# A change to a kernel

A Trainium2 kernel in raw Bass. Each change is traced through the code before it is run; then its result is given, and at the end why.

## The inputs

From the reference program:

~~~python
kernel_name = 'mk_decoder_preln_d1_seqx_r4_4d487b'
~~~

The reference program's inputs, by name, type and shape:

~~~text
x: float32 [8, 256, 256]
ctx_1024: float32 [8, 256, 256]
itok_SxS2_0_2016: int32 [256, 256]
L0_attn_Wq: float32 [256, 256]
L0_attn_Wk: float32 [256, 256]
L0_attn_Wv: float32 [256, 256]
L0_attn_Wo: float32 [256, 256]
L0_attn_gw: float32 [1, 16]
L0_attn_sw: float32 [1, 16]
L0_xattn_igate_w: float32 [8, 768]
L0_xattn_igate_b: float32 [8]
L0_xattn_fgate_w: float32 [8, 768]
L0_xattn_fgate_b: float32 [8]
L0_xattn_rpe: float32 [2017, 256]
L0_xattn_ln_w: float32 [256]
L0_xattn_ln_b: float32 [256]
L0_ffn_rn_g: float32 [256]
L0_ffn_rn_b: float32 [256]
L0_ffn_router_w: float32 [8, 256]
L0_ffn_router_b: float32 [8]
L0_ffn_ln_g: float32 [8, 256]
L0_ffn_ln_b: float32 [8, 256]
L0_ffn_w1: float32 [8, 256, 1024]
L0_ffn_b1: float32 [8, 1024]
L0_ffn_w2: float32 [8, 1024, 256]
L0_ffn_b2: float32 [8, 256]
~~~

## The kernel

This version passes the check below. Parts that the changes do not touch are left out, as marked.

~~~python
from contextlib import ExitStack
import numpy as np
import concourse.bass as bass
from concourse import mybir
from concourse.bass import ds
F32 = mybir.dt.float32
I32 = mybir.dt.int32
ALU = mybir.AluOpType
ACT = mybir.ActivationFunctionType
AX = mybir.AxisListType.X
P = 128
B, S, D = 8, 256, 256
T = B * S // P
HA, DA = 16, 16
HX, DX = 8, 32
E, I = 8, 1024
KC = D // P
HC = HA // KC
XC = HX // KC
# ... lines 20 to 29 left out
NRING = 24
# ... lines 31 to 61 left out
class Chain:
    def __init__(self, eng, sem, base=0):
        self.eng, self.sem, self.n, self.base = eng, sem, 0, base
    def __call__(self, ins):
        self.n += 1
        ins.then_inc(self.sem, 1)
        self.eng.wait_ge(self.sem, self.base + self.n)
def build(nc, x_d, ctx_d, ctxr_d, idx_d, cst_d, wqT_d, wkT_d, wvT_d, woT_d, wk_d, gw_d, sw_d, wg_d, gb_d,
          rpe_d, lnw_d, lnb_d, rng_d, rnb_d, rw_d, rb_d, lg_d, lb_d, w1_d, b1_d, w2_d, b2_d, out_d):
    ctx = ExitStack()
    with ctx:
        phase = ExitStack()
        held = []
        def sem(name):
            h = phase.enter_context(nc.semaphore(name))
            held.append(h)
            return h
# ... lines 79 to 82 left out
        def next_phase():
            with nc.Block() as block:
                @block.sync
                def _(sp):
                    for h in held:
                        sp.sem_clear(h)
            held.clear()
            phase.close()
        def sems(name, n=2):
            return [sem(f"{name}{k}") for k in range(n)]
# ... lines 93 to 100 left out
        hm16 = cst[:, C_HM16:C_HM16 + HC]
        hm32 = cst[:, C_HM32:C_HM32 + XC]
        X = sb("X", [P, T, D])
        QT = sb("QT", [P, KC, B, S])
        KH = sb("KH", [P, (NBLK + 1) * HX * B])
        RING = sb("RING", [P, NRING * D])
# ... lines 107 to 109 left out
        PET = sb("PET", [P, 3, 512])
        GT = sb("GT", [P, 2, 2, HX, B])
        hopi = sb("hopi", [P, NBLK], I32)
        EX = sb("EX", [P, 2, HX * B])
        AT = sb("AT", [P, 2, HX * B])
        psum = [ctx.enter_context(nc.psum_tensor(f"ps{k}", [P, 512], F32)) for k in range(8)]
        slots = sb("slots", [P, 2 * T], I32)
        tile_e = sb("tile_e", [P, NT], I32)
        m_dram = nc.dram_tensor("run_max", [HX * B, S], F32).ap()
        rows_dram = nc.dram_tensor("slot_rows", [NT * P, ROW], F32).ap()
        class Carve:
            def __init__(self, t, size):
                self.t, self.at, self.size = t, 0, size
            def __call__(self, *shape):
                n = int(np.prod(shape))
                a = self.t[:, self.at:self.at + n]
                self.at += n
                assert self.at <= self.size, (self.at, self.size)
                names = [f"d{k}" for k in range(len(shape))]
                if len(shape) == 1:
                    return a
                kw = {k: s for k, s in zip(names, shape)}
                return a.rearrange(f"p ({' '.join(names)}) -> p {' '.join(names)}", **kw)
        def bank(k, *shape):
            n = int(np.prod(shape))
            a = psum[k][:, 0:n]
            if len(shape) == 1:
                return a
            names = [f"d{j}" for j in range(len(shape))]
            return a.rearrange(f"p ({' '.join(names)}) -> p {' '.join(names)}", **dict(zip(names, shape)))
        def passes(eng, step):
            with eng.Fori(0, B // 2 - 1) as i:
                step(i, False)
            step(B // 2 - 1, True)
        cu = Carve(U, U_W)
        ce = Carve(PET[:, :, :].rearrange("p a b -> p (a b)"), 3 * 512)
        wqT, wkT, woT = cu(KC, D), cu(KC, D), cu(KC, D)
        wvx = cu(KC, D + 2 * HA)
        wg6 = cu(6, 2 * HX)
        gbias = cu(2 * HX)
        gwc, swc, swb = cu(1), cu(1), cu(HC)
# ... lines 151 to 156 left out
        v2 = [[cu(HA, 2 * DA), cu(HA, 2 * DA)], [cu(HA, 2 * DA), ce(HA, 2 * DA)]]
        vx = [cu(2, D + 2 * HA) for _ in range(2)]
        am = [cu(2, 4, P) for _ in range(2)]
        sm = [cu(KC, P) for _ in range(2)]
        qblk = [cu(2, HC, P) for _ in range(2)]
# ... lines 162 to 169 left out
        eg = [cu(2, 2 * HA) for _ in range(2)]
        lgg = [cu(2, HA) for _ in range(2)]
        gc = [cu(2, HA) for _ in range(2)]
        coef = [cu(2, HA) for _ in range(2)]
        wkN = qblk[0][:, 0, 0:4, :].rearrange("p a (b c) -> p (a b c)", b=1).rearrange("p (k n) -> p k n", k=KC)
        sp_on = ctx.enter_context(nc.semaphore("sp_on"))
        gat = [ctx.enter_context(nc.semaphore(f"gathered{k}")) for k in range(NGS)]
        ld_idx, ld_cst, ld_x, ld_w = sem("ld_idx"), sem("ld_cst"), sem("ld_x"), sem("ld_w")
        w_ready, w_full = sem("w_ready"), sem("w_full")
        ch_v, ch_a = sem("ch_v"), sem("ch_a")
        mv_r, rstd_r, xn_r = sems("mv_r"), sems("rstd_r"), sems("xn_r")
        mv2_r, rstd2_r, q_r = sems("mv2_r"), sems("rstd2_r"), sems("q_r")
        eg_r, g_r, lg_r, gc_r, vp_r = sems("eg_r"), sems("g_r"), sems("lg_r"), sems("gc_r"), sems("vp_r")
        qb_r, av_d, att_r, cx_r, gct_r, lgx_r = sems("qb_r"), sems("av_d"), sems("att_r"), sems("cx_r"), sems("gct_r"), sems("lgx_r")
        T_full, T_cp, P_full, P_cp = sems("T_full"), sems("T_cp"), sems("P_full"), sems("P_cp")
# ... lines 185 to 188 left out
        def rows_of(n):
            if n < NFIRST or NFIRST + NRING <= n < NPRE + NRING:
                k = n if n < NFIRST else n - NRING
                return KH[:, k * D:(k + 1) * D]
            k = (n - NFIRST if n < NPRE else n - NPRE - NRING) % NRING
            return RING[:, k * D:(k + 1) * D]
# ... lines 195 to 201 left out
        with nc.Block() as block:
            @block.sync
            def _(sp):
                sp.dma_start(hopi[:, :], idx_d).then_inc(ld_idx, 16)
                prime(sp, T_cp, P_cp, S_cp, att_r)
                sp.dma_start(X[:, 0:4], x_d[0:2].rearrange("b (c p) d -> p (b c) d", p=P)).then_inc(ld_x, 16)
                sp.dma_start(cst[:, :], cst_d).then_inc(ld_cst, 16)
                for dst, src in ((wqT, wqT_d), (wkT, wkT_d), (wvx[:, :, 0:D], wvT_d), (woT, woT_d), (wkN, wk_d)):
                    sp.dma_start(dst, src.rearrange("(k p) n -> p k n", p=P)).then_inc(ld_w, 16)
                sp.dma_start(wg6, wg_d.rearrange("(k p) n -> p k n", p=P)).then_inc(ld_w, 16)
                sp.dma_start(gbias, gb_d.partition_broadcast(P)).then_inc(ld_w, 16)
                sp.dma_start(gwc, gw_d).then_inc(ld_w, 16)
                sp.dma_start(swc, sw_d).then_inc(ld_w, 16)
                sp.dma_start(X[:, 4:T], x_d[2:B].rearrange("b (c p) d -> p (b c) d", p=P)).then_inc(ld_x, 16)
                with sp.Fori(0, B // 2) as i:
                    for u in range(2):
                        sp.wait_ge(T_cp[u], TU * i + 1)
                        sp.sem_inc(sp_on, 1)
                        sp.dma_start(cx[u], ctx_d[ds(2 * i + u, 1)].rearrange("o (c p) d -> p (o c) d", p=P)) \
                            .then_inc(cx_r[u], 16)
            @block.gpsimd
            def _(pool):
                pool.wait_ge(ld_idx, 16)
                for n in range(NPRE + NRING):
                    gather(pool, n)
            @block.tensor
            def _(pe):
                pe.wait_ge(ld_w, 16 * 9)
                pe.wait_ge(ld_cst, 16)
                pe.wait_ge(w_ready, 1)
                for k in range(KC):
                    for o in range(KC):
                        mm = pe.matmul(bank(0, 512)[:, k * HA + o * HC:k * HA + (o + 1) * HC],
                                       wkN[:, o, k * P:(k + 1) * P], swb, start=True, stop=True)
                mm.then_inc(w_full, 1)
                pe.wait_ge(w_ready, 2)
# ... lines 238 to 242 left out
                with pe.Fori(0, B // 2) as i:
# ... lines 244 to 262 left out
                    def cum(u):
                        pe.wait_ge(lg_r[u], i + 1)
                        pe.wait_ge(P_cp[u], PU * i + P_CUM + 1)
                        o = bank(4 * u + 1, 2, HA)
# ... lines 267 to 269 left out
                    def state(u):
# ... lines 271 to 273 left out
                        for j in range(KC):
                            mm = pe.matmul(o[:, j, :], ktok[u][:, j * P:(j + 1) * P],
                                           packed(v2[u][0])[:, j * XC:(j + 1) * XC],
                                           start=True, stop=True)
                        mm.then_inc(P_full[u], 1)
                    def score(u, n):
# ... lines 280 to 284 left out
                        pe.matmul(bank(4 * u + 2, 512), kT[u][:, j, c * P:(c + 1) * P],
                                  qblk[u][:, n // 2 % 2, half:HC:2, :],
                                  start=True, stop=True).then_inc(S_full[u], 1)
                    def values(u, n):
# ... lines 289 to 297 left out
                        for hh in range(4):
                            mm = pe.matmul(o[32 * hh:32 * hh + 32], v2[u][c][:, j * HC + 2 * hh + half, :],
# ... lines 300 to 328 left out
                    def gates(u, part):
# ... lines 330 to 341 left out
                        if part == 1:
# ... lines 343 to 349 left out
                    both(p_tok, wvx, D + 2 * HA, 0, P_V0)
                    both(p_tok, wvx, D + 2 * HA, 1, P_V1)
# ... lines 352 to 366 left out
            def _(act):
                act.preload_act_table_set("natural_log_exp_and_others")
                def rs(i, u, ready, done, link):
                    act.wait_ge(ready[u], i + 1)
                    link(nc.scalar.activation(rstd[u], mv[u][:, :, 1], ACT.Ln, bias=eps_ap[:, 0:1]))
                    nc.scalar.activation(rstd[u], rstd[u], ACT.Exp, scale=-0.5).then_inc(done[u], 1)
# ... lines 373 to 376 left out
                def step(i, last):
                    link = Chain(act, ch_a, HEAD + i * CHAIN)
                    def t_copy(u, dsts, use):
                        act.wait_ge(T_full[u], TU * i + use + 1)
                        for dst in dsts:
                            ins = nc.scalar.activation(dst, bank(4 * u, KC, S), ACT.Copy)
                        ins.then_inc(T_cp[u], 1)
                    def p_copy(u, dst, shape, use):
                        act.wait_ge(P_full[u], PU * i + use + 1)
                        nc.scalar.activation(dst, bank(4 * u + 1, *shape), ACT.Copy).then_inc(P_cp[u], 1)
# ... lines 387 to 392 left out
                    for c in range(2):
                        for u in range(2):
                            p_copy(u, vx[u][:, c, :], (D + 2 * HA,), P_V0 + c)
                    for u in range(2):
                        act.wait_ge(P_cp[u], PU * i + P_V1 + 1 + 1)
                        nc.scalar.activation(eg[u], vx[u][:, :, D:D + 2 * HA], ACT.Exp, scale=-1.0).then_inc(eg_r[u], 1)
# ... lines 399 to 409 left out
                    for u in range(2):
                        act.wait_ge(S_full[u], SU * i + 6)
                        nc.scalar.activation(lgx[u], lgg[u].unsqueeze(3).to_broadcast([P, 2, HA, DA]), ACT.Copy)                             .then_inc(lgx_r[u], 1)
# ... lines 413 to 418 left out
                        rs(i, u, mv2_r, rstd2_r, link)
                    for u in range(2):
                        t_copy(u, [QT[:, :, ds(2 * i + u, 1), :].squeeze(2) if not last else QT[:, :, 2 * i + u, :], qT[u]], T_Q)
                    assert last or link.n == CHAIN
# ... lines 423 to 440 stand in the diff
                pads = [0]
                for u in range(2):
                    for c in range(2):
                        ins = nc.vector.memset(v2[u][c], 0.0)
                def stats(i, u, done, link):
                    t0 = 4 * i + 2 * u
                    spacer()
                    for c in range(2):
                        ins = nc.vector.bn_stats(st[u][:, c, :], X[:, ds(t0 + c, 1)].rearrange("p o d -> p (o d)"))
# ... lines 450 to 454 left out
                def norm(i, u, dst, ready, done):
                    dve.wait_ge(ready[u], i + 1)
                    t0 = 4 * i + 2 * u
                    for c in range(2):
                        ins = nc.vector.tensor_scalar(dst[u][:, c, :], X[:, ds(t0 + c, 1)].rearrange("p o d -> p (o d)"),
                                                      mv[u][:, c, 0:1], rstd[u][:, c:c + 1], ALU.subtract, ALU.mult)
                    ins.then_inc(done[u], 1)
                link = Chain(dve, ch_v, 1)
                dve.wait_ge(ld_x, 16)
                for u in range(2):
# ... lines 465 to 470 stand in the diff
                    link = Chain(dve, ch_v, HEAD + i * CHAIN)
                    def blocks(u, m):
                        c, j = m // 2, m % 2
                        if m == 0:
# ... lines 475 to 477 left out
                        q = qT[u][:, j, c * P:(c + 1) * P].unsqueeze(1).to_broadcast([P, HC, P])
                        nc.vector.tensor_tensor(qblk[u][:, m % 2], q, hm16.unsqueeze(2).to_broadcast([P, HC, P]),
                                                ALU.mult).then_inc(qb_r[u], 1)
# ... lines 481 to 483 left out
                    for u in range(2):
                        dve.wait_ge(eg_r[u], i + 1)
                        link(nc.vector.tensor_scalar(eg[u], eg[u], 1.0, None, ALU.add))
                        link(nc.vector.reciprocal(eg[u], eg[u]))
                        nc.vector.tensor_scalar(coef[u], eg[u][:, :, 0:HA], 1e-6, None, ALU.max).then_inc(g_r[u], 1)
                    def masked(u, n):
# ... lines 490 to 492 left out
                        nc.vector.tensor_tensor(am[u][:, n % 2], bank(4 * u + 2, 4, P),
                                                tri.unsqueeze(1).to_broadcast([P, 4, P]), ALU.mult) \
# ... lines 495 to 497 left out
                    for u in range(2):
                        dve.wait_ge(P_full[u], PU * i + P_CUM + 1)
                        ins = nc.vector.tensor_scalar(gc[u], bank(4 * u + 1, 2, HA), -30.0, 30.0, ALU.max, ALU.min)
                        ins.then_inc(P_cp[u], 1)
                        dve.wait_ge(lg_r[u], i + 1)
                        link(nc.vector.tensor_tensor(coef[u], vx[u][:, :, D + HA:D + 2 * HA], eg[u][:, :, HA:2 * HA],
                                                     ALU.mult))
                    for u in range(2):
                        dve.wait_ge(gc_r[u], i + 1)
                        link(nc.vector.tensor_scalar(gc[u], gc[u], 1e-6, None, ALU.add))
                        link(nc.vector.reciprocal(eg[u][:, :, 0:HA], gc[u]))
                        link(nc.vector.tensor_tensor(coef[u], coef[u], eg[u][:, :, 0:HA], ALU.mult))
                        for c in range(2):
                            ins = nc.vector.tensor_tensor(packed(v2[u][c]),
                                                          vx[u][:, c, 0:D].rearrange("p (a s e) -> p a s e", s=2, e=DA),
                                                          coef[u][:, c, :].rearrange("p (a s) -> p a s", s=2).unsqueeze(3)
                                                          .to_broadcast([P, HA // 2, 2, DA]), ALU.mult)
                        ins.then_inc(vp_r[u], 1)
                    for n in range(1, SU):
# ... lines 517 to 527 left out
                        if n == 1:
                            for u in range(2):
                                dve.wait_ge(P_full[u], PU * i + P_STATE + 1)
                                ins = nc.vector.tensor_tensor(sm[u], bank(4 * u + 1, KC, P),
                                                              blkm.unsqueeze(1).to_broadcast([P, KC, P]), ALU.mult)
# ... lines 533 to 537 left out
                    for u in range(2):
                        dve.wait_ge(gct_r[u], i + 1)
                        dve.wait_ge(av_d[u], SU * i + SU)
                        nc.vector.scalar_tensor_tensor(xnT[u], gcT[u], 1e-6, bank(4 * u + 3, KC, S), ALU.add, ALU.mult) \
                            .then_inc(att_r[u], 1)
                    for u in range(2):
                        dve.wait_ge(P_full[u], PU * i + P_OUT + 1)
                        xt = X[:, ds(4 * i + 2 * u, 2), :]
                        nc.vector.tensor_tensor(xt, bank(4 * u + 1, 2, D), xt, ALU.add).then_inc(P_cp[u], 1)
# ... lines 547 to 551 left out
                    for u in range(2):
                        dve.wait_ge(P_full[u], PU * i + P_GATE + 1)
                        for c in range(2):
                            o = GT[:, c, :, :, ds(2 * i + u, 1)].rearrange("p g h o -> p (g h) o")
                            ins = nc.vector.tensor_tensor(o, bank(4 * u + 1, 2, 2 * HX)[:, c, :].unsqueeze(2),
                                                          gbias.unsqueeze(2), ALU.add)
# ... lines 558 to 564 stand in the diff
        turned, prod = sem("turned"), sem("prod")
        pet_r, kh_cp = sems("pet_r"), sems("kh_cp")
        NPAIR = (NBLK + 1) // 2
        NGRP = (NBLK + GRP - 1) // GRP
# ... lines 569 to 572 left out
            return sum(16 * (min(NBLK, (k + 1) * GRP) - k * GRP) for k in range(g % NGS, g + 1, NGS))
        def turn_copy(copy, wait, q):
            wait(turned, q + 1)
            if q >= 3:
# ... lines 577 to 582 stand in the diff
            n = min(NBLK, (g + 1) * GRP)
            wait(prod, (n + 1) // 2)
            w = (n - g * GRP) * HX * B
            if g >= NMIX:
# ... lines 587 to 593 left out
            for k in range(2):
                n0, n1 = max(1, g * GRP + 4 * k), g * GRP + 4 * k + 4
                w = n1 - n0
                ins = nc.vector.copy_predicated(out[:, 4 * k + 4 - w:4 * k + 4],
                                                tri.bitcast(I32)[:, n0 - 1:n1 - 1].unsqueeze(2).to_broadcast([P, w, HX * B]),
# ... lines 599 to 609 left out
        with nc.Block() as block:
# ... lines 611 to 616 left out
            def _(pool):
                for n in range(NPRE + NRING, NBLK):
                    last = n - NRING if n >= NPRE + 2 * NRING else n - NPRE - NRING + NFIRST
# ... lines 620 to 622 left out
            def _(pe):
# ... lines 624 to 635 left out
                def products(q):
# ... lines 637 to 640 left out
                    pet = PET[:, q % 3, :].rearrange("p (n j m) -> p n j m", n=2, j=KC)
                    for n in tiles(q):
                        for j in range(KC):
                            if g < NMIX:
                                o = mixed(g)[n % GRP // 4].rearrange("p n (j h b) s -> p n j h b s", j=KC, h=XC)[:, n % 4, j]
                                if n == 0:
                                    rhs = QBLK[:, j, :, :, S - 1:S].to_broadcast([P, XC, B, 2])
                                else:
                                    rhs = QBLK[:, j, :, :, n - 1:S - n + 1:S - 2 * n]
                            else:
                                o = bank(4 + 2 * (g % 2), GRP, KC, XC, B)[:, n % GRP, j]
                                rhs = QBLK[:, j, :, :, n - 1]
                            mm = pe.matmul(o, pet[:, n % 2, j, :], rhs, start=True, stop=True, skip_group_check=True)
                    mm.then_inc(prod, 1)
# ... lines 655 to 683 stand in the diff
                for g in range(2):
                    for c in range(2):
                        mm = pe.transpose(bank(0, 2, 2, P)[0:R, g, c, :], GT[:, c, g].rearrange("p h b -> p (h b)"), ident)
                mm.then_inc(r_full, 1)
# ... lines 688 to 693 left out
            def _(act):
# ... lines 695 to 697 left out
                nc.scalar.activation(r_l, r_t, ACT.Exp, scale=-1.0).then_inc(r_ach, 1)
# ... lines 699 to 701 left out
                nc.scalar.activation(EX[:, :, :], bank(2, 2, R), ACT.Exp, scale=-1.0)
            @block.vector
            def _(dve):
# ... lines 705 to 710 left out
                link(nc.vector.tensor_tensor_scan(r_F, r_one, r_t, 0.0, ALU.mult, ALU.add))
                link(nc.vector.tensor_tensor(r_a, ig, r_F, ALU.subtract))
                nc.vector.tensor_tensor_scan(r_M, r_a, r_a, -3.0e38, ALU.max, ALU.max).then_inc(r_nm, 1)
                dve.wait_ge(r_nm, 1)
                nc.vector.tensor_tensor(r_ml, r_F, r_M, ALU.add)
                nc.vector.tensor_copy(r_rev[:, 0:P], r_a[:, S - 1:P - 1:-1]).then_inc(r_am, 1)
                dve.wait_ge(r_tt, 1)
# ... lines 718 to 743 stand in the diff
        h_cp, var_r, mrs_r, hn_r, x2_r = sems("h_cp"), sems("var_r"), sems("mrs_r"), sems("hn_r"), sems("x2_r")
        m_ch, m_ach = sem("m_ch"), sem("m_ach")
        AU, BU = 4, 3
        with nc.Block() as block:
# ... lines 748 to 759 stand in the diff
                        sp.wait_ge(A_full[u], AU * i + 1)
                        sp.sem_inc(sp_on, 1)
                        sp.wait_ge(v1_r[u], i + 1)
                        sp.sem_inc(sp_on, 1)
                        sp.dma_start(mx[u][:, 0].rearrange("p h d -> p (h d)"),
                                     ctx_d[ds(2 * i + u, 1), 0:P].rearrange("o p d -> p (o d)")).then_inc(mx_r[u], 16)
                        sp.dma_start(mx[u][:, 1].rearrange("p h d -> p (h d)"),
                                     ctxr_d[ds(2 * i + u, 1)].rearrange("o p d -> p (o d)")).then_inc(mx_r[u], 16)
                        for j in range(KC):
                            sp.wait_ge(ex_r[j], 2 * i + u + 1)
# ... lines 770 to 779 stand in the diff
                ins.then_inc(m_cst, 1)
                pool.wait_ge(m_cst, 1)
                def mask(i, u, j):
                    pool.wait_ge(ex_r[j], 2 * i + u + 1 + 1)
                    nc.gpsimd.tensor_tensor(Dm[j][:, :, 0:P], Dm[j][:, :, 0:P],
                                            tri.unsqueeze(1).to_broadcast([P, XC, P]), ALU.mult)
                    nc.gpsimd.tensor_tensor(Dm[j][:, :, S:S + P], Dm[j][:, :, S:S + P],
                                            trirev.unsqueeze(1).to_broadcast([P, XC, P]), ALU.mult) \
                        .then_inc(dec_r[j], 1)
                def residual(i, u):
                    pool.wait_ge(hn_r[u], i + 1)
                    h = tmp[u].rearrange("p a b -> p (a b)")[:, 0:2 * D].rearrange("p (c d) -> p c d", c=2)
                    nc.gpsimd.tensor_tensor(h, h, lnwb.unsqueeze(1).to_broadcast([P, 2, D]), ALU.mult).then_inc(x2_r[u], 1)
                    pool.wait_ge(x2_r[u], 3 * i + 1 + 1)
                    nc.gpsimd.tensor_tensor(h, h, lnbb.unsqueeze(1).to_broadcast([P, 2, D]), ALU.add).then_inc(x2_r[u], 1)
                    pool.wait_ge(x2_r[u], 3 * i + 2 + 1)
                    xt = X[:, ds(4 * i + 2 * u, 2), :]
                    nc.gpsimd.tensor_tensor(xt, xt, h, ALU.add).then_inc(x2_r[u], 1)
# ... lines 798 to 809 left out
            def _(pe):
# ... lines 811 to 818 left out
                def score(i, u, m):
# ... lines 820 to 826 left out
                    if q < 2:
                        rhs = QBLK[:, j, 2 * q:2 * q + 2, b, :].rearrange("p h o s -> p h (o s)")
                        lhs = mk[u][:, j, 0:P]
                    else:
                        rhs = QBLK[:, j, :, b, P:S].rearrange("p h o s -> p h (o s)")
                        lhs = mk[u][:, j, P:S]
                    pe.matmul(o, lhs, rhs, start=True, stop=True).then_inc((B_full if m % 2 else A_full)[u], 1)
                def values(i, u, j):
# ... lines 835 to 838 left out
                    for hh in range(XC):
                        h = j * XC + hh
                        for c in range(2):
                            o = bank(4 * u + 2 + c, HX, NVX)[:, h, :]
                            mm = pe.matmul(o, Dm[j][:, hh, c * P:(c + 1) * P], v1[u][:, 0, h, :],
                                           start=True, stop=(c == 0), skip_group_check=True)
                        mm = pe.matmul(o, Dm[j][:, hh, S:S + P], v1[u][:, 1, h, :],
# ... lines 846 to 873 left out
            def _(act):
# ... lines 875 to 878 left out
                def vals(i, u):
                    act.wait_ge(h_cp[u], i + 1)
                    nc.scalar.activation(v1[u][:, :, :, 0:DX], mx[u], ACT.Copy).then_inc(v1_r[u], 1)
                def decay(i, u, j, link):
# ... lines 883 to 891 left out
                    nc.scalar.activation(Dm[j], Dm[j], ACT.Exp, scale=-1.0).then_inc(ex_r[j], 1)
                def rs(i, u, link):
                    act.wait_ge(var_r[u], i + 1)
                    link(nc.scalar.activation(hmu[u], hmu[u], ACT.Ln, bias=eps_ap[:, 0:1], scale=1.0 / DX))
                    nc.scalar.activation(hmu[u], hmu[u], ACT.Exp, scale=-0.5).then_inc(mrs_r[u], 1)
# ... lines 897 to 919 left out
            def _(dve):
                def weights(i, u, m):
# ... lines 922 to 935 left out
                    if q == 2:
                        nc.vector.tensor_tensor(tt[:, :, ::-1], sc[:, :, ::-1], kh, ALU.add).then_inc(cpd, 1)
                    else:
                        nc.vector.tensor_tensor(tt, sc, kh, ALU.add).then_inc(cpd, 1)
# ... lines 940 to 942 left out
                    nc.vector.tensor_tensor(d, tt, d, ALU.mult).then_inc(c_r[j], 1)
                def finish(i, u, link):
# ... lines 945 to 969 left out
                    nc.vector.tensor_reduce(out=hmf, in_=sq, op=ALU.add, axis=AX).then_inc(var_r[u], 1)
                def scale(i, u):
# ... lines 972 to 1023 left out
        f_ld, f_w, f_rb = sem("f_ld"), sem("f_w"), sem("f_rb")
        fmv_r, frs_r, zt_r = sems("fmv_r", FS), sems("frs_r", FS), sems("zt_r", FS)
        FT_full, FT_cp, FL_full, FL_cp = sems("FT_full", FS), sems("FT_cp", FS), sems("FL_full", FS), sems("FL_cp", FS)
        f_ch, f_ach, f_df, f_ex, f_cb = sem("f_ch"), sem("f_ach"), sem("f_df"), sem("f_ex"), sem("f_cb")
        f_ct, f_cc, f_bb, f_pk, f_ps, f_sl = sem("f_ct"), sem("f_cc"), sem("f_bb"), sem("f_pk"), sem("f_ps"), sem("f_sl")
        f_wt, f_sc, f_x, f_st = sem("f_wt"), sem("f_sc"), sem("f_x"), sem("f_st")
        with nc.Block() as block:
            @block.sync
            def _(sp):
# ... lines 1033 to 1041 left out
                sp.dma_start(out_d[0:B * S].rearrange("(t p) d -> p t d", p=P), X[:, :, :]).then_inc(f_st, 16)
                sp.dma_start(out_d[B * S:B * S + P], X[:, 0]).then_inc(f_st, 16)
# ... lines 1044 to 1046 left out
            def _(pool):
                pool.wait_ge(f_sl, 1)
                pool.wait_ge(f_cb, 1)
                for u in range(FS):
                    pool.wait_ge(FT_cp[u], B // FS + 1)
                for k in range(2 * T):
                    pool.indirect_dma_start(out=rows_dram, out_offset=bass.IndirectOffsetOnAxis(ap=slots[:, k:k + 1], axis=0),
                                            in_=ZR[:, k % T, :], in_offset=None).then_inc(f_sc, 16)
                pool.wait_ge(f_sc, 16 * 2 * T)
            @block.tensor
            def _(pe):
# ... lines 1058 to 1079 left out
                pe.matmul(bank(1, T * E), ones, picked.rearrange("p t e -> p (t e)"), start=True, stop=True).then_inc(f_ps, 1)
# ... lines 1081 to 1092 left out
            def _(act):
                with act.Fori(0, B // FS) as i:
                    link = Chain(act, f_ach, FS * i)
                    for u in range(FS):
                        act.wait_ge(fmv_r[u], i + 1)
                        link(nc.scalar.activation(frs[u], fmv[u][:, :, 1], ACT.Ln, scale=1 + LN_EPS, bias=eps_ap[:, 1:2]))
                        nc.scalar.activation(frs[u], frs[u], ACT.Exp, scale=-0.5).then_inc(frs_r[u], 1)
                    for u in range(FS):
                        act.wait_ge(FT_full[u], i + 1)
                        nc.scalar.activation(ZR[:, ds(2 * FS * i + 2 * u, 2), 0:D], hid[u], ACT.Copy)
                        nc.scalar.activation(zs[u], bank(u, KC, S), ACT.Copy).then_inc(FT_cp[u], 1)
# ... lines 1104 to 1110 left out
            def _(dve):
# ... lines 1112 to 1116 left out
                for k in range(KC):
                    nc.vector.tensor_scalar(rnbb[:, k, :], ones, rnbc[:, k:k + 1], None, ALU.mult)
                    ins = nc.vector.tensor_scalar(rwp[:, k, :], rwT[:, k, :], rngc[:, k:k + 1], None, ALU.mult)
                ins.then_inc(f_w, 1)
                dve.wait_ge(f_rb, 1)
                nc.vector.tensor_tensor(rbb, bank(7, E), rbb, ALU.add)
                FCHAIN = FS
                with dve.Fori(0, B // FS) as i:
                    link = Chain(dve, f_ch, FCHAIN * i)
                    def tokens(u, c):
                        return X[:, ds(2 * FS * i + 2 * u + c, 1)].rearrange("p o d -> p (o d)")
# ... lines 1128 to 1136 left out
                    for u in range(FS):
                        dve.wait_ge(frs_r[u], i + 1)
                        dve.wait_ge(FT_cp[u], i + 1)
                        for c in range(2):
                            ins = nc.vector.tensor_scalar(hid[u][:, c, :], tokens(u, c), fmv[u][:, c, 0:1],
                                                          frs[u][:, c:c + 1], ALU.subtract, ALU.mult)
                        ins.then_inc(zt_r[u], 1)
                    for u in range(FS):
                        dve.wait_ge(FL_full[u], i + 1)
                        nc.vector.tensor_tensor(LG[:, ds(2 * FS * i + 2 * u, 2), :], bank(4 + u, 2, E),
                                                rbb.unsqueeze(1).to_broadcast([P, 2, E]), ALU.add).then_inc(FL_cp[u], 1)
                    assert link.n == FCHAIN, link.n
                for u in range(FS):
                    dve.wait_ge(FL_cp[u], B // FS + 1)
                link = Chain(dve, f_ch, FCHAIN * (B // FS))
                iota = cst[:, C_IOTA:C_IOTA + E].unsqueeze(1).to_broadcast([P, T, E])
                def wide(a):
                    return a.unsqueeze(2).to_broadcast([P, T, E])
                src = LG
                for k, m in enumerate((M1, M2)):
                    link(nc.vector.tensor_reduce(out=m, in_=src, op=ALU.max, axis=AX))
                    link(nc.vector.tensor_tensor(EQ, src, wide(m), ALU.is_ge))
                    link(nc.vector.tensor_tensor(EQ, EQ, iota, ALU.mult))
                    link(nc.vector.tensor_reduce(out=IX, in_=EQ, op=ALU.min, axis=AX))
                    link(nc.vector.tensor_tensor(OH[k], iota, wide(IX), ALU.is_equal))
                    if k == 0:
                        link(nc.vector.tensor_scalar(LG2, OH[0], -3.0e38, None, ALU.mult))
                        link(nc.vector.tensor_tensor(LG2, LG2, LG, ALU.add))
                        src = LG2
                nc.vector.tensor_tensor(picked, OH[0], OH[1], ALU.add).then_inc(f_pk, 1)
                nc.vector.tensor_tensor(M2, M2, M1, ALU.subtract).then_inc(f_df, 1)
                dve.wait_ge(f_ps, 1)
                link(nc.vector.tensor_copy(count, bank(1, T, E).rearrange("p t e -> p e t")))
                link(nc.vector.tensor_tensor_scan(upto.rearrange("p e t -> p (e t)"), cst[:, C_RESET:C_RESET + E * T],
                                                  count.rearrange("p e t -> p (e t)"), 0.0, ALU.mult, ALU.add))
                link(nc.vector.tensor_tensor(over, upto[:, :, T - 1:T].to_broadcast([P, E, T]),
                                             cst[:, C_CNT:C_CNT + T].unsqueeze(1).to_broadcast([P, E, T]), ALU.is_gt))
                link(nc.vector.tensor_reduce(out=ntile, in_=over, op=ALU.add, axis=AX))
                link(nc.vector.tensor_tensor_scan(tile_end, ones[:, 0:E], ntile, 0.0, ALU.mult, ALU.add))
                link(nc.vector.tensor_tensor(open_, tile_end.unsqueeze(1).to_broadcast([P, NT, E]),
                                             cst[:, C_TILE:C_TILE + NT].unsqueeze(2).to_broadcast([P, NT, E]), ALU.is_le))
                link(nc.vector.tensor_reduce(out=tile_f, in_=open_, op=ALU.add, axis=AX))
                nc.vector.tensor_scalar(tile_e[:, :], tile_f, float(E - 1), None, ALU.min)
                link(nc.vector.tensor_tensor(base, tile_end, ntile, ALU.subtract))
                link(nc.vector.tensor_scalar(base, base, float(P), -1.0, ALU.mult, ALU.add))
                link(nc.vector.tensor_tensor(upto, upto, count, ALU.subtract))
                link(nc.vector.tensor_tensor(slot_of, upto.rearrange("p e t -> p t e"),
                                             base.unsqueeze(1).to_broadcast([P, T, E]), ALU.add))
                link(nc.vector.tensor_tensor(slot_of, bank(0, T, E), slot_of, ALU.add))
                for k in range(2):
                    link(nc.vector.tensor_tensor(EQ, OH[k], slot_of, ALU.mult))
                    link(nc.vector.tensor_reduce(out=slot_f[:, k * T:(k + 1) * T], in_=EQ, op=ALU.add, axis=AX))
                nc.vector.tensor_copy(slots[:, :], slot_f).then_inc(f_sl, 1)
                dve.wait_ge(f_ex, 1)
                link(nc.vector.tensor_scalar(PR, M2, 1.0, None, ALU.add))
                link(nc.vector.reciprocal(PR, PR))
                link(nc.vector.tensor_tensor(M2, M2, PR, ALU.mult))
                link(nc.vector.tensor_tensor(OH[0], OH[0], wide(PR), ALU.mult))
                link(nc.vector.tensor_tensor(OH[1], OH[1], wide(M2), ALU.mult))
                nc.vector.tensor_tensor(comb, OH[0], OH[1], ALU.add).then_inc(f_cb, 1)
                dve.wait_ge(f_bb, 1)
# ... lines 1198 to 1204 stand in the diff
        meta = [cg(1 + E) for _ in range(2)]
        hT = [cg(KC, P) for _ in range(2)]
        w1c = [QT[:, u].rearrange("p b s -> p (b s)").rearrange("p (k n) -> p k n", k=KC) for u in range(2)]
        gel = [cg(NI, P) for _ in range(2)]
# ... lines 1209 to 1212 left out
        Z_full, h_r, w1_v, w1_a, U_full, gel_r, Y_full, y_r, put = counters = [
            sem(n) for n in ("Z_full", "h_r", "w1_v", "w1_a", "U_full", "gel_r", "Y_full", "y_r", "put")]
        z_ld, meta_ld, scat = sems("z_ld"), sems("meta_ld"), sem("scat")
# ... lines 1216 to 1229 left out
        with nc.Block() as block:
# ... lines 1231 to 1250 left out
            def _(pool):
                def step(n, u, i):
                    pool.wait_ge(y_r, done(n))
                    nc.gpsimd.tensor_tensor(pool_pad[:, 2 * u:2 * u + 1], ones[:, 0:1], ones[:, 1:2], ALU.mult)
                    pool.indirect_dma_start(out=out_d, out_offset=bass.IndirectOffsetOnAxis(ap=tok[:, u:u + 1], axis=0),
                                            in_=ysb[u], in_offset=None, bounds_check=B * S + P - 1, oob_is_err=True,
                                            compute_op=ALU.add).then_inc(scat, 16)
                    pool.wait_ge(scat, 16 * (n + 1))
                    nc.gpsimd.tensor_tensor(pool_pad[:, 2 * u + 1:2 * u + 2], ones[:, 0:1], ones[:, 1:2], ALU.mult) \
# ... lines 1260 to 1319 left out
            def _(dve):
                def weights(n, u, i):
# ... lines 1322 to 1326 left out
                    nc.vector.tensor_scalar(b1c[u], b1s[:, one(e), :].rearrange("p o n -> p (o n)"), 1.0, None,
                                            ALU.mult).then_inc(w1_v, 1)
# ... lines 1329 to 1339 left out
                def step(n, u, i):
# ... lines 1341 to 1348 left out
                    nc.vector.tensor_scalar(ysb[u], bank(7, 2, D)[:, u], meta[u][:, ds(e + 1, 1)], None,
                                            ALU.mult).then_inc(y_r, 1)
# ... lines 1351 to 1377 left out
~~~

## The check

Each version is built for the chip and then run in the instruction-level simulator with its race detector on. The run must end, and the outputs must be finite and agree with the reference within bounds. A version can fail by a data race, a semaphore race, a deadlock, NaN or inf, wrong values, a read of memory that it has not written, or a refusal by the build. The simulator fills memory that was never written with NaN and refuses most reads of bytes that still belong to an earlier tile.

## Change 1, to the kernel above

~~~diff
--- before.py
+++ after.py
@@ -423,18 +423,9 @@
                 passes(act, step)
             @block.vector
             def _(dve):
-                dve.wait_ge(ld_cst, 16)
-                dve.wait_ge(ld_w, 16 * 9)
                 nc.vector.memset(eps_ap[:, 0:1], LN_EPS)
                 nc.vector.memset(eps_ap[:, 1:2], LN_EPS ** 2)
                 nc.vector.memset(wvx[:, :, D:D + 2 * HA], 0.0).then_inc(ch_v, 1)
-                nc.vector.tensor_scalar(swb, hm16, swc, None, ALU.mult).then_inc(w_ready, 1)
-                nc.vector.tensor_tensor(wg6[:, 2:4, :], wg6[:, 2:4, :], wg6[:, 4:6, :], ALU.add)
-                dve.wait_ge(ch_v, 1)
-                for k in range(KC):
-                    nc.vector.tensor_scalar(wvx[:, k, D + k * HC:D + (k + 1) * HC], hm16, gwc, None, ALU.mult)
-                dve.wait_ge(w_full, 1)
-                nc.vector.tensor_copy(wvx[:, :, D + HA:D + 2 * HA], bank(0, KC, HA)).then_inc(w_ready, 1)
                 def spacer():
                     nc.vector.memset(pad_v[:, pads[0] % 8:pads[0] % 8 + 1], 0.0)
                     pads[0] += 1
@@ -465,6 +456,15 @@
                     stats(0, u, mv_r, link)
                 for u in range(2):
                     norm(0, u, xna, rstd_r, xn_r)
+                dve.wait_ge(ld_cst, 16)
+                dve.wait_ge(ld_w, 16 * 9)
+                nc.vector.tensor_scalar(swb, hm16, swc, None, ALU.mult).then_inc(w_ready, 1)
+                nc.vector.tensor_tensor(wg6[:, 2:4, :], wg6[:, 2:4, :], wg6[:, 4:6, :], ALU.add)
+                dve.wait_ge(ch_v, 1)
+                for k in range(KC):
+                    nc.vector.tensor_scalar(wvx[:, k, D + k * HC:D + (k + 1) * HC], hm16, gwc, None, ALU.mult)
+                dve.wait_ge(w_full, 1)
+                nc.vector.tensor_copy(wvx[:, :, D + HA:D + 2 * HA], bank(0, KC, HA)).then_inc(w_ready, 1)
                 dve.wait_ge(ld_x, 32)
                 HEAD, CHAIN = 3, 16
                 def step(i, last):
@@ -558,7 +558,6 @@
                         ins.then_inc(P_cp[u], 1)
                     assert last or link.n == CHAIN, link.n
                 passes(dve, step)
-        next_phase()
         QBLK = U[:, 0:KC * XC * B * S].rearrange("p (j h b s) -> p j h b s", j=KC, h=XC, b=B)
         KHv = KH[:, :].rearrange("p (s h b) -> p s h b", h=HX, b=B)
         qblk_v, qblk_a, late_cp, filled = sem("qblk_v"), sem("qblk_a"), sem("late_cp"), sem("filled")
@@ -577,6 +576,9 @@
                 wait(prod, q - 2)
             w = len(tiles(q)) * KC * P
             copy(PET[:, q % 3, 0:w], bank(q % 4, 512)[:, 0:w]).then_inc(pet_r[q % 2], 1)
+        QP = P // 2
+        def query_parts(part):
+            return slice(part * QP, (part + 1) * QP), slice(S - (part + 1) * QP, S - part * QP)
         def mixed(g):
             return [bank(4 + 2 * (g % 2) + k, GRP // 2, HX * B, 2) for k in range(2)]
         def group_copy(copy, wait, g):
@@ -655,29 +657,40 @@
                 for q in range(NPAIR + 2):
                     if q < NPAIR:
                         turn(q)
-                    if q == 2:
-                        pe.wait_ge(qblk_v, 1)
-                        pe.wait_ge(qblk_a, 1)
+                    if q >= 2 and (q == 2 or (q - 2) * 2 % QP == 0 and (q - 2) * 2 <= P - QP):
+                        pe.wait_ge(qblk_v, (q - 2) * 2 // QP + 1)
+                        pe.wait_ge(qblk_a, (q - 2) * 2 // QP + 1)
                     if q >= 2:
                         products(q - 2)
             @block.scalar
             def _(act):
-                for h in range(XC):
-                    ins = nc.scalar.activation(QBLK[:, 1, h], QT[:, 1], ACT.Copy, scale=hm32[:, h:h + 1])
-                ins.then_inc(qblk_a, 1)
+                for part in range(P // QP):
+                    for sl in query_parts(part):
+                        for h in range(XC):
+                            ins = nc.scalar.activation(QBLK[:, 1, h, :, sl], QT[:, 1, :, sl], ACT.Copy, scale=hm32[:, h:h + 1])
+                    ins.then_inc(qblk_a, 1)
                 copies(lambda o, a: nc.scalar.activation(o, a, ACT.Copy), act.wait_ge, 0)
             @block.vector
             def _(dve):
-                for h in range(XC):
-                    ins = nc.vector.tensor_scalar(QBLK[:, 0, h], QT[:, 0], hm32[:, h:h + 1], None, ALU.mult)
-                ins.then_inc(qblk_v, 1)
+                for part in range(P // QP):
+                    for sl in query_parts(part):
+                        for h in range(XC):
+                            ins = nc.vector.tensor_scalar(QBLK[:, 0, h, :, sl], QT[:, 0, :, sl], hm32[:, h:h + 1], None,
+                                                          ALU.mult)
+                    ins.then_inc(qblk_v, 1)
                 copies(nc.vector.tensor_copy, dve.wait_ge, 1)
-        next_phase()
         R = HX * B
-        cr = Carve(RING, NRING * D)
+        cr = Carve(RING[:, 4096:], NRING * D - 4096)
         r_t, r_l, r_F, r_a, r_M, r_ml, r_rev, r_one = [cr(S)[0:R] for _ in range(8)]
         r_full, r_ch, r_ab, r_ln, r_nm, r_am = sem("r_full"), sem("r_ch"), sem("r_ab"), sem("r_ln"), sem("r_nm"), sem("r_am")
         r_tt, r_dma, r_ach = sem("r_tt"), sem("r_dma"), sem("r_ach")
+        cp = Carve(PET[:, :, :].rearrange("p a b -> p (a b)"), 3 * 512)
+        v1 = [cp(2, HX, DX + 1) for _ in range(2)]
+        lnwb = cp(D)
+        rwT, rngc, rnbc, rbb = cp(KC, E), cp(KC), cp(KC), cp(E)
+        kept = cp.at - (KC * E + 2 * KC + E)
+        lnbb = QT[:, :, :, :].rearrange("p j b s -> p (j b s)")[:, KC * B * S - D:]
+        m_ld = sem("m_ld")
         with nc.Block() as block:
             @block.tensor
             def _(pe):
@@ -718,26 +731,27 @@
                 nc.vector.tensor_scalar(AT[:, :, :], bank(1, 2, R), -1.0, None, ALU.mult)
             @block.sync
             def _(sp):
+                sp.dma_start(lnwb, lnw_d.partition_broadcast(P)).then_inc(m_ld, 16)
+                sp.dma_start(lnbb, lnb_d.partition_broadcast(P)).then_inc(m_ld, 16)
+                sp.dma_start(rwT, rw_d.rearrange("(k p) n -> p k n", p=P)).then_inc(m_ld, 16)
+                sp.dma_start(rngc, rng_d).then_inc(m_ld, 16)
+                sp.dma_start(rnbc, rnb_d).then_inc(m_ld, 16)
+                sp.dma_start(rbb, rb_d.partition_broadcast(P)).then_inc(m_ld, 16)
+                sp.wait_ge(m_ld, 16 * 6)
                 sp.wait_ge(r_nm, 1)
                 sp.dma_start(m_dram, r_M).then_inc(r_dma, 16)
                 sp.wait_ge(r_dma, 16)
         co = Carve(RING, NRING * D)
         cq = Carve(QT[:, :, :, :].rearrange("p j b s -> p (j b s)"), KC * B * S)
-        cp = Carve(PET[:, :, :].rearrange("p a b -> p (a b)"), 3 * 512)
         NVX = DX + 1
         mx = [co(2, HX, DX) for _ in range(2)]
         mk = [co(KC, S) for _ in range(2)]
         nm = [co(XC, S) for _ in range(2)]
         Dm = [cq(XC, S + P) for _ in range(2)]
         tmp = [co(2, 512) for _ in range(2)]
-        v1 = [cp(2, HX, NVX) for _ in range(2)]
         pst = [cq(2, HX) for _ in range(2)]
         hmu = [cq(2, HX) for _ in range(2)]
-        lnwb = cp(D)
-        rwT, rngc, rnbc, rbb = cp(KC, E), cp(KC), cp(KC), cp(E)
-        kept = cp.at - (KC * E + 2 * KC + E)
-        lnbb = cq(D)
-        m_ld, m_cst, m_par = sem("m_ld"), sem("m_cst"), sem("m_par")
+        m_cst = sem("m_cst")
         mx_r, nm_r, v1_r, mk_r = sems("mx_r"), sems("nm_r"), sems("v1_r"), sems("mk_r")
         A_full, B_full, A_cp, B_cp = sems("A_full"), sems("B_full"), sems("A_cp"), sems("B_cp")
         ex_r, dec_r, c_r, pv_r = sems("ex_r"), sems("dec_r"), sems("c_r"), sems("pv_r")
@@ -748,12 +762,6 @@
             @block.sync
             def _(sp):
                 prime(sp, A_full, v1_r, ex_r, pv_r, h_cp, A_cp, B_cp, x2_r)
-                sp.dma_start(rwT, rw_d.rearrange("(k p) n -> p k n", p=P)).then_inc(m_par, 16)
-                sp.dma_start(rngc, rng_d).then_inc(m_par, 16)
-                sp.dma_start(rnbc, rnb_d).then_inc(m_par, 16)
-                sp.dma_start(rbb, rb_d.partition_broadcast(P)).then_inc(m_par, 16)
-                sp.dma_start(lnwb, lnw_d.partition_broadcast(P)).then_inc(m_ld, 16)
-                sp.dma_start(lnbb, lnb_d.partition_broadcast(P)).then_inc(m_ld, 16)
                 m_v = m_dram.rearrange("(h b) s -> b h s", b=B)
                 with sp.Fori(0, B // 2) as i:
                     for u in range(2):
@@ -770,10 +778,8 @@
                             sp.sem_inc(sp_on, 1)
                             sp.dma_start(nm[j], m_v[ds(2 * i + u, 1), j * XC:(j + 1) * XC].rearrange("o h s -> (o h) s")
                                          .partition_broadcast(P)).then_inc(nm_r[j], 16)
-                sp.wait_ge(m_par, 16 * 4)
             @block.gpsimd
             def _(pool):
-                pool.wait_ge(m_ld, 32)
                 nc.gpsimd.tensor_scalar(lnwb, lnwb, 1.0, None, ALU.add)
                 for u in range(2):
                     ins = nc.gpsimd.memset(v1[u][:, :, :, DX:NVX], 1.0)
@@ -1198,7 +1204,6 @@
                 for t in range(0, T, 2):
                     ins = nc.vector.tensor_tensor(X[:, t:t + 2, :], bank(t // 2, 2, D), X[:, t:t + 2, :], ALU.add)
                 ins.then_inc(f_x, 1)
-        next_phase()
         NI = I // P
         cg = Carve(RING, NRING * D)
         z_in = [cg(D) for _ in range(2)]
~~~

### Trace

1. The diff, in order:
- DVE prologue: the `ld_cst`/`ld_w` waits, `swb`, `wg6`, the `gwc` columns, the `w_full` wait and the copy from PSUM bank 0 move behind `stats(0,u)` and `norm(0,u)`. The `eps_ap` and `wvx` memsets stay first and lose their waits.
- `next_phase()` is removed after block 1, after the products block, and before `cg`.
- `QBLK` is built in two parts (`QP = 64`). PE waits `qblk_v`/`qblk_a` at 1 and then at 2.
- The `r_*` tiles move to `RING[:, 4096:]`.
- `v1`, `lnwb`, `rwT`, `rngc`, `rnbc`, `rbb` (PET) and `lnbb` (QT tail) are carved earlier. Their six DMAs move into the r block on `m_ld`. `m_par`, its wait and the pool wait on `m_ld` go.

2. Prologue semaphore values. The `wvx` memset gives `ch_v` 1. `link = Chain(dve, ch_v, 1)` then runs in `stats` for u=0,1, and `HEAD = 3` says one link each, so the values are 2 and 3. The first link waits for 2, which needs both the memset and the link instruction. All increments come from the DVE. The later `dve.wait_ge(ch_v, 1)` is met at value 3, after the memset has certainly finished, so the `gwc` columns are written over finished zeros. The loop base 3 still matches.

3. Does ACT see `eps_ap`? `rs` waits `mv_r[u]`, raised in `stats`. The chain wait for 2 lies before it and covers the memset queue up to `wvx`. The Trainium skill's PSUM page calls the VectorE queue strict FIFO, and the eps memsets stand in front of the `wvx` one. Closed.

4. Does the early `wvx` memset hit the DMA? The DMA writes `wvx[:, :, 0:D]` and the memset writes `D:D+32` of each 288-element row. The bytes are disjoint, in interleaved ranges. A detector working on bytes sees nothing.

5. Could `norm` clobber weights not yet used? `wkN` lies in `qblk[0]` and is read by PE before `w_full`. `norm` writes `xna`, whose carve is in left-out lines. The printed `cu` calls take successive ranges, and `wkN` is the only printed alias inside U in this phase. No printed line makes `xna` one.

6. Could the reordering deadlock? DVE waits `ld_x` 16 (DMA), then `rstd_r` from ACT, whose `rs` needs `mv_r`, already raised. Then come `ld_w`, `w_ready` 1, PE's weight matmuls, `w_full`, and `w_ready` 2. PE waits `w_ready` 1 without needing `xn_r`. The ACT lines before its step are left out; the printed `rs` waits only for `mv_r`. The cycle does not form. `wait_ge(ld_x, 16)` with two DMAs on one semaphore deserves care: the skill's DMA page says increments of two DMAs in flight can mix. The two DMAs and the wait had no order between them before either, since the `ld_w` wait does not hold back the second X DMA. The change opens no new pairing.

7. `QBLK` parts. Part 0 covers queries 0:64 and 192:256; part 1 covers 64:128 and 128:192. Their union is all 256.
- The mixed rhs is `n - 1:S - n + 1:S - 2 * n`, which picks n-1 and 255-n. For n=1 that is 0 and 254; n=0 takes 255. Both lie in part 0.
- n=63 gives 62 and 192, still part 0.
- n=64 gives 63 and 191, and 191 is in part 1.

8. Does the wait for part 1 come before n=64? With pairs of tiles (`NPAIR`, `n % 2`), n=64 is in `products(32)`, called at q=34. There `(34-2)*2 = 64`, `64 % 64 == 0` and `64 <= 64`, so the waits are for `64 // 64 + 1 = 2`. At q=2 the value is 1. At q=66 the number is 128, above 64, so no wait for 3 is issued. n=127 gives 126 and 128, covered by part 1. The edge at 64 falls exactly on the right side.

9. Do the producers get there? ACT and DVE each write both slices of a part for four heads, raise by 1, repeat, and only then enter `copies`. PE never holds them between parts. The final increment sits on the last instruction of a FIFO engine. Reads for n below 64 and writes of 64:192 touch different bytes. Shapes are `[P, B, 64]` on both sides.

10. r tiles: 6144-4096 = 2048 elements, and eight tiles of 256 need 2048, so the carve assert holds exactly. RING readers belong to the previous block. In the m block `tmp` covers 4096..6144; `r_M`'s DMA is awaited through `r_dma` before that block.

11. Early parameters. PET: `v1` 2·528 = 1056, `lnwb` to 1312, then 16+2+2+8, ending at 1340 of 1536; `kept` stays 1312. The printed r block reads no PET. The product copies that used PET are in an earlier Block. `lnbb` is QT 3840..4096. The m carve of QT is 2·1536 + 32 + 32 = 3136, so there is no overlap with `Dm`, `pst` or `hmu`. QT's last reader printed is the `QBLK` build, also an earlier Block.

12. Who orders the DMAs for the pool's `tensor_scalar(lnwb, ...)`? `sp.wait_ge(m_ld, 16 * 6)` needs all six completions, and SP leaves its block only afterwards. The boundary between the r and m Blocks had no `next_phase()` before either. EX and AT are written in the r block with no printed increment, so Block boundaries carry that order. The same boundary covers `lnwb`, `lnbb` and the router weights.

13. Removed clears. Were values relied on to be zero? Later phases use newly created names (`qblk_v`, `r_full`, `m_ld`, `A_full`, `Z_full`), each taken while the earlier ones of its merged phase are still held, so no stale count is reused. The printed names of the merged phases do not repeat. Space: phase 1 prints 50, products about 10, r 9 plus `m_ld`, m about 37, roughly 110 with left-out ones. The f and MoE names add perhaps 60. The `next_phase()` after the m block stays, so the two groups are not held together, and each stays below the 256 semaphores on the core, of which some are reserved. Removing a clear also removes a possible race with it.

14. Weighing. No printed fault was found. The riskiest new access is the read of query 191 for n=64, closed by the wait for 2 at q=34. Next comes `lnwb` without a pool wait, closed by `sp.wait_ge(m_ld, 16 * 6)` and the Block end. What remains is the unseen `xna` carve and ACT prologue. The forecast is a pass.

Verdict before the run: it passes the check (chance of passing: 80 in 100).

### Result

The version failed with a semaphore race.

~~~text
SemaphoreRace: SP (I-72) increments semaphore 114:ld_x from 16 to 32 and is not ordered after DVE (I-958)'s wait for it >= 16, which can be met by SP (I-61) (incremented it to 16) and also by this update: on hardware the wait may pass after either.
~~~

## Trying a fix

Step 6 saw the two DMAs on `ld_x` but wrongly held that no new pairing opens. SP's I-61 loads `X[:, 0:4]` and makes the count 16; SP's I-72 loads `X[:, 4:T]` and makes it 32. DVE's I-958 waits for 16. SP issues both without a wait between, so I-72's engine increments can help fill that 16 while I-61's data is incomplete. Before, DVE first waited for `ld_w` 144, from nine DMAs issued behind I-61; their strongly ordered increments likely proved I-61 finished. Moving that wait behind `stats` and `norm` set the race off. The second increment must follow the first. An SP wait for 16 supplies this, keeps DVE's new order and both totals, and needs no semaphore. The other moved loads, on `m_ld`, are awaited only at their full 96.

~~~diff
--- before.py
+++ after.py
@@ -213,4 +213,5 @@
                 sp.dma_start(gwc, gw_d).then_inc(ld_w, 16)
                 sp.dma_start(swc, sw_d).then_inc(ld_w, 16)
+                sp.wait_ge(ld_x, 16)
                 sp.dma_start(X[:, 4:T], x_d[2:B].rearrange("b (c p) d -> p (b c) d", p=P)).then_inc(ld_x, 16)
                 with sp.Fori(0, B // 2) as i:
~~~

SP now issues the second load only after the first has counted 16, so DVE's wait for 16 can be met by the first alone, and the later wait for 32 keeps its total. The first load needs no engine that waits on SP, so no cycle forms, and space and semaphore counts stay. What remains is a fault that this message hid, such as an alias of `xna` in a left-out carve or a later phase without its clears. Chance of passing: 83 in 100.

The patched version passed the check.

The run confirms that ordering the second `ld_x` increment behind the first removes the race, and no hidden fault showed; it does not prove the guess about the old `ld_w` wait, and the patched version was not run on a chip. The patch cures the fault with more order than needed: the overlap of the two X loads is lost, and SP's later issues wait too. A separate semaphore for the second load, with each wait for 32 on `ld_x` changed to wait for it, would avoid that. The try's "The second increment must follow the first." is too strict: an order after DVE's wait would serve as well.

## Why change 1 failed

For a wait for at least a count, an uncounted increment is safe when it is ordered after the wait or after the increments that the wait counted. Here it was ordered after neither.

Before the change, `dve.wait_ge(ld_cst, 16)` and `dve.wait_ge(w_full, 1)` also stood in front. The Trainium skill's DMA page says that completion is not FIFO per issuing engine, so such waits protect a chip only where the awaited loads use every engine of the first X load. A chip could be harmed (not run): by the same page, two DMAs in flight on one semaphore can fill a count early, so `bn_stats` could read stale parts of `X`.

The trace in hindsight. Step 6 went wrong. It recalled that increments of two DMAs can mix, and then dismissed it with "The change opens no new pairing." It compared only the second load with the wait, and did not ask what had placed the first load before that wait.

Step 1 had already listed the `ld_cst`/`ld_w` waits and the `w_full` wait as moved behind `stats` and `norm`. Listing what the DVE knows at its first `ld_x` wait shows the loss: ten completions before (one `ld_cst`, nine `ld_w`), none from SP after. `dve.wait_ge(ld_x, 32)` further down shows that 16 was a partial count.

Step 14 inherits the error where it says that what remains is the unseen `xna` carve and ACT prologue. The recounted numbers of steps 7, 8, 10 and 11 hold, and the patched version keeps them.

To carry over. When a change moves waits behind a wait for a partial count of a semaphore that several instructions increment, check whether each increment that the wait does not count is ordered after the wait or after the increments that it counts, and treat the moved waits as possible protection.
